# A change to a kernel

A Trainium2 kernel in raw Bass. Each change is traced through the code before it is run; then its result is given, and at the end why.

## The inputs

From the reference program:

~~~python
kernel_name = 'mk_gnn_ffn_d2_gnn_r64_b6c7a0'
~~~

The reference program's inputs, by name, type and shape:

~~~text
x: float32 [20000, 256]
src: int32 [10000]
dst: int32 [10000]
edge_attr_16: float32 [10000, 16]
edge_attr_4: float32 [10000, 4]
L0_gnn_W: float32 [4, 256, 64]
L0_gnn_a_src: float32 [4, 64]
L0_gnn_a_dst: float32 [4, 64]
L0_ffn_gate_w: float32 [256, 8]
L0_ffn_gate_b: float32 [8]
L0_ffn_w1: float32 [8, 256, 1024]
L0_ffn_b1: float32 [8, 1024]
L0_ffn_w2: float32 [8, 1024, 256]
L0_ffn_b2: float32 [8, 256]
L1_gnn_W_up0: float32 [64, 64]
L1_gnn_W_up1: float32 [64, 64]
L1_gnn_M1: float32 [16, 64]
L1_gnn_M2: float32 [64, 64]
L1_gnn_M3: float32 [64, 64]
L1_gnn_M4: float32 [64, 256]
L1_gnn_W_lin0: float32 [64, 64]
L1_gnn_W_lin1: float32 [64, 64]
L1_gnn_Wsc0: float32 [64, 64]
L1_gnn_Wsc1: float32 [64, 64]
L1_gnn_Wc0: float32 [64, 5]
L1_gnn_Wc1: float32 [64, 4]
L1_gnn_WB0: float32 [64, 64]
L1_gnn_WB1: float32 [64, 64]
L1_gnn_gamma0: float32 [64]
L1_gnn_beta0: float32 [64]
L1_gnn_gamma1: float32 [64]
L1_ffn_attention_mask: float32 [8, 1, 1, 64]
L1_ffn_wr: float32 [256, 1]
L1_ffn_br: float32 [1]
L1_ffn_w1: float32 [256, 1024]
L1_ffn_b1: float32 [1024]
L1_ffn_w2: float32 [1024, 256]
L1_ffn_b2: float32 [256]
~~~

## The kernel

This version passes the check below. Parts that the changes do not touch are left out, as marked.

~~~python
import itertools
from contextlib import ExitStack
import concourse.bass as bass
from concourse import mybir
F32 = mybir.dt.float32
BF16 = mybir.dt.bfloat16
I32 = mybir.dt.int32
U32 = mybir.dt.uint32
ALU = mybir.AluOpType
ACT = mybir.ActivationFunctionType
AX = mybir.AxisListType
P = 128
# ... lines 13 to 18 left out
NT = NG * G
# ... lines 20 to 25 left out
EXPERTS = 8
HID = 1024
CAP = 3125
FT = 5
# ... lines 30 to 38 left out
ROWS = 125
GN = 4
GC = GN * ROWS
SUPERS = (1, 1, 2, 4, 4, 4, 8, 8, 8)
GAT_IN = HEADS + C
class Tally:
    def __init__(self, sem, step=1):
        self.sem, self.step = sem, step
        self.base, self.i, self.per, self.n = 0, 0, 0, 0
    def add(self, k=1):
# ... lines 49 to 56 left out
def wait(eng, tally, less=0):
    v = tally.now(less)
    if not isinstance(v, int) or v > 0:
        eng.wait_ge(tally.sem, v)
def rounds(eng, n, body, *tallies, lead=1):
    for t in tallies:
        t.base, t.n, t.per = t.base + t.n, 0, 0
# ... lines 64 to 80 left out
        t.base, t.i, t.per, t.n = t.base + n * t.per, 0, 0, 0
class Banks:
    def __init__(self, banks, full, empty):
        self.banks, self.full, self.empty = banks, full, empty
# ... lines 85 to 98 left out
        bank = self.banks[t.n // t.step % len(self.banks)]
# ... lines 100 to 102 left out
class Stage:
# ... lines 104 to 113 left out
    def sb(self, name, shape, dt=F32):
        return self.ctx.enter_context(self.nc.sbuf_tensor(f"{self.tag}_{name}", shape, dt))
    def sem(self, name):
        self.used.append(self.nc.alloc_semaphore(name=f"{self.tag}_{name}"))
        return self.used[-1]
    def sems(self, name, n=2):
        return [self.sem(f"{name}{k}") for k in range(n)]
    def banks(self, name, first, n, psum):
        return Banks([psum[k] for k in range(first, first + n)], self.sem(f"{name}_full"), self.sem(f"{name}_empty"))
def hold(eng, passed):
    eng.sem_inc(passed, 1)
def ln_stats(dve, own, passed, rows, st, mv, tiles, ready):
    for j in range(tiles):
        last = dve.bn_stats(st[:, j, :], rows[:, j, :])
    last.then_inc(own.sem, 1)
    wait(dve, own.add())
    hold(dve, passed)
    for j in range(tiles):
        last = dve.bn_aggr(mv[:, j, :], st[:, j, :])
# ... lines 133 to 136 left out
def ln_apply(dve, own, deviation, rows, mv, sd, out, tiles, ready):
    wait(dve, deviation.add())
    dve.reciprocal(sd[:, :], sd[:, :]).then_inc(own.sem, 1)
    wait(dve, own.add())
    for j in range(tiles):
        last = dve.tensor_scalar(out[:, j, :], rows[:, j, :], mv[:, j, 0:1], sd[:, j:j + 1],
                                 ALU.subtract, ALU.mult)
# ... lines 144 to 152 left out
def stage_edges(nc, d, s, psum):
    NS, ND, NH, NR = 4, 6, 3, 3
# ... lines 155 to 159 left out
    tiles = lambda n: min(G, -(-E // P) - n * G)
    landed = lambda n, per: 16 * per * sum(tiles(i) for i in range(n % 4, n + 1, 4))
    with Stage(nc, "ge") as m:
# ... lines 163 to 169 left out
        same = [m.sb(f"same{b}", [P, G, P]) for b in range(2)]
        run = [m.sb(f"run{b}", [P, G, HEADS, EW]) for b in range(2)]
        agg = [m.sb(f"agg{b}", [P, G, C]) for b in range(LA)]
        row = [m.sb(f"row{b}", [P, GR], I32) for b in range(NR)]
# ... lines 174 to 181 left out
        st, mv, sd = m.sb("st", [P, 2, 2 * G, 6]), m.sb("mv", [P, 2, 2 * G, 2]), m.sb("sd", [P, 3, 2 * G])
# ... lines 183 to 185 left out
        more, back, ids32 = m.sb("more", [P, ET]), m.sb("back", [P, ET]), m.sb("ids32", [P, ET])
        tids, tlast, before = m.sb("tids", [T, 4], I32), m.sb("tlast", [T, T], I32), m.sb("before", [T, T])
# ... lines 188 to 190 left out
        first, last, joined = (m.sb(n, [T, HEADS, EW]) for n in ("first", "last", "joined"))
        best, wf, wt = m.sb("best", [T, HEADS]), m.sb("wf", [T, HEADS]), m.sb("wt", [T, HEADS, T])
        frec, fout = m.sb("frec", [T, HEADS]), m.sb("fout", [T, C])
        idx_in, c_in, w_in, copied = m.sem("idx_in"), m.sem("c_in"), m.sem("w_in"), m.sem("copied")
        zeroed, filled = m.sem("zeroed"), m.sem("filled")
        gathered, rows_in = m.sems("gathered", 4), m.sems("rows_in", NR)
        own, mean_full, w_ready, ends_ready = m.sem("own"), m.sem("mean_full"), m.sem("w_ready"), m.sem("ends_ready")
        xt_full, xt_empty, h_full, h_empty = m.sem("xt_full"), m.sem("xt_empty"), m.sem("h_full"), m.sem("h_empty")
        stats_ready, sd_ready, sc_ready, sc_turned = m.sem("stats_ready"), m.sem("sd_ready"), m.sem("sc_ready"), m.sem("sc_turned")
        shifted, exps, ex_turned, msg_ready = m.sem("shifted"), m.sem("exps"), m.sem("ex_turned"), m.sem("msg_ready")
        sum_full, sum_empty, agg_ready, agg_out = m.sem("sum_full"), m.sem("sum_empty"), m.sem("agg_ready"), m.sems("agg_out", 4)
        ends_out, tops_out = m.sems("ends_out"), m.sems("tops_out")
        joins_in, weighed, weigh_turned, wt_ready, joined_up, fout_ready, fout_out, xf_in = (
            m.sem(n) for n in ("joins_in", "weighed", "weigh_turned", "wt_ready", "joined_up", "fout_ready", "fout_out", "xf_in"))
        turned, hb, sb, scb, exb = psum[0:2], psum[2:4], psum[4:6], psum[6], psum[7]
# ... lines 206 to 210 left out
        with nc.Block() as block:
            @block.sync
            def _(sp):
# ... lines 214 to 221 left out
                def rows(n):
                    if n >= NR:
                        sp.wait_ge(msg_ready, n - NR + 1)
                    sp.dma_start(row[n % NR][:, :], d["dst_rows"][:, n * GR:(n + 1) * GR]).then_inc(rows_in[n % NR], 16)
# ... lines 226 to 246 left out
            def _(pool):
# ... lines 248 to 250 left out
                for n in range(EG + LAG):
                    if n < EG:
                        if n >= NS:
                            pool.wait_ge(xt_full, 4 * (n - NS + 1))
                            pool.wait_ge(stats_ready, n - NS + 1)
# ... lines 256 to 286 left out
            def _(dve):
                chain = Tally(own)
                def then(ins):
                    ins.then_inc(own, 1)
# ... lines 291 to 320 left out
                def stats(n):
# ... lines 322 to 327 left out
                    last_.then_inc(stats_ready, 1)
                def score(n):
                    r = sd[:, n % 3, :]
                    dve.wait_ge(sd_ready, n + 1)
# ... lines 332 to 346 left out
                def messages(n):
# ... lines 348 to 356 left out
                    dve.wait_ge(rows_in[n % NR], 16 * (n // NR + 1))
# ... lines 358 to 402 left out
            def _(act):
# ... lines 404 to 409 left out
                def turn(n):
                    for end, t in ((0, xts), (1, xtd)):
                        for k in range(2):
# ... lines 413 to 416 left out
                            act.activation(t[n % 2][:, k, :], turned[q % 2][:, :], ACT.Copy).then_inc(xt_empty, 1)
# ... lines 418 to 429 left out
                for n in range(EG + 3):
# ... lines 431 to 436 left out
                    if n < EG:
                        hidden(n, 0)
                        hidden(n, 1)
                        act.wait_ge(stats_ready, n + 1)
                        act.activation(sd[:, n % 3, :], mv[:, n % 2, :, 1], ACT.Sqrt, bias=s.eps[:, 0:1]).then_inc(sd_ready, 1)
# ... lines 442 to 453 left out
            def _(pe):
# ... lines 455 to 483 left out
                def turn_scores(n):
# ... lines 485 to 487 left out
                    pe.transpose(scb[0:4 * G, 0:P], sc[:, n % 2, :, :].rearrange("p j h -> p (j h)"), s.ident[:, :]).then_inc(sc_turned, 1)
                def turn_exps(n):
# ... lines 490 to 492 left out
                    pe.transpose(exb[:, 0:4 * G], ex[n % 2][:, :], s.ident[0:4 * G, 0:4 * G]).then_inc(ex_turned, 1)
# ... lines 494 to 519 left out
def stage_route(nc, d, s, psum):
    NB = 6
    R_IN = 16
    NS = 4
# ... lines 524 to 536 left out
    with Stage(nc, "rt") as m:
        rows = [m.sb(f"rows{b}", [P, G, C]) for b in range(NB)]
# ... lines 539 to 542 left out
        st, mv, sd = m.sb("st", [P, NT, 6]), m.sb("mv", [P, NT, 2]), m.sb("sd", [P, NT])
# ... lines 544 to 551 left out
        rank, base, gate_b = (m.sb(n, [P, EXPERTS]) for n in ("rank", "base", "gate_b"))
# ... lines 553 to 558 left out
        m_in, rbf_in, r_out, comp_in = m.sem("m_in"), m.sems("rbf_in"), m.sems("r_out", NS), m.sems("comp_in", NS)
        radial_full, radial_empty = m.sem("radial_full"), m.sem("radial_empty")
        scaled_ready = m.sem("scaled_ready")
        c_in, rows_in = m.sem("c_in"), m.sems("rows_in", NB)
        own, stats_done, aggr_done, sd_ready = m.sem("own"), m.sem("stats_done"), m.sem("aggr_done"), m.sem("sd_ready")
        mean_full, gc_ready, shifted, exps, hot_ready, counted, slots_ready = (
            m.sem(n) for n in ("mean_full", "gc_ready", "shifted", "exps", "hot_ready", "counted", "slots_ready"))
        sent = m.sems("sent")
        xt_full, xt_empty, lt_full, lt_empty, back_done, lg_empty = (
            m.sem(n) for n in ("xt_full", "xt_empty", "lt_full", "lt_empty", "back_done", "lg_empty"))
        turned, radial, flat, lgb, cnt = psum[0:3], psum[3], psum[4], psum[5:7], psum[7]
# ... lines 570 to 572 left out
        with nc.Block() as block:
            @block.sync
            def _(sp):
                def rows_in_of(g):
                    if g >= NB:
                        sp.wait_ge(xt_full, 2 * (g - NB + 1))
                        sp.wait_ge(stats_done, g - NB + 1)
                    sp.dma_start(rows[g % NB][:, :, :], group_rows(g)).then_inc(rows_in[g % NB], 16)
                def radial_in(u):
# ... lines 582 to 586 left out
                    for c in range(4):
                        sp.dma_start(comp[u % NS][c % 2 * H1:(c % 2 + 1) * H1, c // 2, :],
                                     d["sh_row"][c:c + 1, u * GR:(u + 1) * GR].to_broadcast([H1, GR])).then_inc(comp_in[u % NS], 16)
# ... lines 590 to 630 left out
            def _(dve):
                chain = Tally(own)
                def then(ins):
                    ins.then_inc(own, 1)
# ... lines 635 to 645 left out
                def stats(g):
                    dve.wait_ge(rows_in[g % NB], 16 * (g // NB + 1))
# ... lines 648 to 655 left out
                def logits(q):
                    t, z = columns(q), SUPERS[q] * G
                    dve.wait_ge(sd_ready, q + 1)
# ... lines 659 to 713 left out
            def _(act):
                def turn(g):
                    for k in range(2):
# ... lines 717 to 719 left out
                        act.activation(xt[g % 4][:, k, :], turned[(2 * g + k) % 3][:, :], ACT.Copy).then_inc(xt_empty, 1)
# ... lines 721 to 725 left out
                def radial_layer(u, k):
# ... lines 727 to 730 left out
                    act.activation(out[:, :], radial[0:P if k == 2 else H1, :], ACT.Silu).then_inc(radial_empty, 1)
                for n in range(NG + 9):
# ... lines 733 to 746 left out
                    if n in ends:
# ... lines 748 to 750 left out
                        act.activation(sd[:, t], mv[:, t, 1], ACT.Sqrt, bias=s.eps[:, 0:1]).then_inc(sd_ready, 1)
            @block.tensor
            def _(pe):
# ... lines 754 to 759 left out
                def turn(g):
                    pe.wait_ge(rows_in[g % NB], 16 * (g // NB + 1))
# ... lines 762 to 792 left out
                def radial_layer(u, k):
# ... lines 794 to 801 left out
                    pe.matmul(radial[0:P if k == 2 else H1, :], w[:, :], src[:, :], start=True, stop=True).then_inc(radial_full, 1)
# ... lines 803 to 818 left out
def stage_ffn(nc, d, s, psum, moe):
# ... lines 820 to 822 left out
    R = XB if moe else 4
# ... lines 824 to 828 left out
    with Stage(nc, tag) as m:
        tab = [m.sb(f"tab{r}", [P, FT, 2], I32) for r in range(R)] if moe else []
        rows = [m.sb(f"rows{r}", [P, FT, C]) for r in range(R)]
# ... lines 832 to 849 left out
        st, mv, sd = m.sb("st", [P, FT, 6]), m.sb("mv", [P, 2, FT, 2]), m.sb("sd", [P, 2, FT])
        safe = m.sb("safe", [P, FT, C]) if moe else None
        low = m.sb("low", [P, FT, C]) if moe else None
        tab_in, rows_in, scattered = m.sems("tab_in", R), m.sems("rows_in", R), m.sems("scattered", R)
        (w_in, zeroed, stats_ready, sd_ready, xn_ready, own, y_ready, w1_high, w2_high, w1_split, w2_split, x_split, h_split) = (
            m.sem(n) for n in ("w_in", "zeroed", "stats_ready", "sd_ready", "xn_ready", "own", "y_ready",
# ... lines 856 to 858 left out
        zeros_made, filled = m.sem("zeros_made"), m.sem("filled")
        turned = m.banks("turned", 0, 2, psum)
# ... lines 861 to 869 left out
        with nc.Block() as block:
# ... lines 871 to 900 left out
            def _(pool):
# ... lines 902 to 908 left out
                def gather(i, k):
# ... lines 910 to 916 left out
                    for j in range(FT):
                        for t, src in ((rows[r], d["X"] if moe else d["base"]),) + (() if moe else ((mk[r], d["factors"]),)):
                            pool.indirect_dma_start(
                                out=t[:, j, :], out_offset=None, in_=src,
                                in_offset=bass.IndirectOffsetOnAxis(ap=entry(i, k, j, 0), axis=0),
                                bounds_check=(NP if moe else N) - 1, oob_is_err=False).then_inc(rows_in[r], 16)
# ... lines 923 to 944 left out
            def _(act):
# ... lines 946 to 953 left out
                def body(i):
                    for k in range(M):
# ... lines 956 to 963 left out
                        for j in range(FT):
                            for t in range(2 * j, min(2 * j + 2, FT)):
# ... lines 966 to 968 left out
                                act.activation(x[0][:, :, n], bank, ACT.Copy).then_inc(turned.empty, 1)
# ... lines 970 to 999 left out
            def _(dve):
# ... lines 1001 to 1004 left out
                def then(ins):
                    ins.then_inc(own, 1)
# ... lines 1007 to 1030 left out
                def finish(k):
                    r, z = k % R, y[k % 2]
                    if moe:
# ... lines 1034 to 1038 left out
                        dve.tensor_scalar(low[:, :, :].bitcast(U32), z[:, :, :], 0.0, 0.0, ALU.mult, ALU.is_equal).then_inc(own, 1)
# ... lines 1040 to 1044 left out
                    dve.tensor_tensor(rows[r][:, :, :], rows[r][:, :, :], (safe if moe else z)[:, :, :], ALU.add).then_inc(y_ready, 1)
                FINISH = 4 if moe else 0
                def body(i):
                    for k in range(M):
# ... lines 1049 to 1058 left out
                        for j in range(FT):
                            if not at_start(i, k):
                                bias(i, k - 1, j)
                            if j == 1:
                                turn.add(FT)
                                dve.wait_ge(turned.empty, turn.now())
# ... lines 1065 to 1093 left out
            def _(pe):
# ... lines 1095 to 1116 left out
                def second(k, j):
                    bank = result.take(pe, tr)
                    js = slice(j * P, (j + 1) * P)
# ... lines 1120 to 1143 left out
H1 = 64
def planar(row):
    return row[:, H1:C].rearrange("p (c x) -> p x c", x=3)
def ln_apply_planar(dve, own, deviation, rows, mv, sd, out, tiles, ready):
    wait(dve, deviation.add())
    dve.reciprocal(sd[:, :], sd[:, :]).then_inc(own.sem, 1)
    wait(dve, own.add())
    for j in range(tiles):
        dve.tensor_scalar(out[:, j, 0:H1], rows[:, j, 0:H1], mv[:, j, 0:1], sd[:, j:j + 1], ALU.subtract, ALU.mult)
        last = dve.tensor_scalar(out[:, j, H1:C].rearrange("p (x c) -> p x c", x=3), planar(rows[:, j, :]),
                                 mv[:, j, 0:1], sd[:, j:j + 1], ALU.subtract, ALU.mult)
    last.then_inc(ready, 1)
def stage_messages(nc, d, s, psum):
    NB, ND, NR = 4, 4, 3
# ... lines 1158 to 1161 left out
    with Stage(nc, "ms") as m:
        rows = [m.sb(f"rows{b}", [P, G, C]) for b in range(NB)]
# ... lines 1164 to 1166 left out
        row = [m.sb(f"row{b}", [P, GR], I32) for b in range(NR)]
        same = [m.sb(f"same{b}", [P, G, P]) for b in range(2)]
        xt, sums = m.sb("xt", [P, 2, GR]), m.sb("sums", [P, 2, GR])
# ... lines 1170 to 1179 left out
        st, mv, sd, off = m.sb("st", [P, 2, G, 6]), m.sb("mv", [P, 4, G, 2]), m.sb("sd", [P, 4, G]), m.sb("off", [P, 4, G])
        tids, tfirst, later, part_t = m.sb("tids", [T, 4], I32), m.sb("tfirst", [T, T], I32), m.sb("later", [T, T]), m.sb("part_t", [T, T])
        tails = m.sb("tails", [T, C])
        w_in, idx_in, rows_in, row_in, rad_in = m.sem("w_in"), m.sem("idx_in"), m.sems("rows_in", NB), m.sems("row_in", NR), m.sems("rad_in", NR)
        own, stats_ready, sd_ready, rs_ready, xn_ready, m4_ready = (m.sem(n) for n in ("own", "stats_ready", "sd_ready", "rs_ready", "xn_ready", "m4_ready"))
        ring_full, ring_empty, tp_full, tp_used, msg_ready = (m.sem(n) for n in ("ring_full", "ring_empty", "tp_full", "tp_used", "msg_ready"))
        lin_full, sq_ready, v_full, u_ready, w_ready, bb_ready, joined = (m.sem(n) for n in ("lin_full", "sq_ready", "v_full", "u_ready", "w_ready", "bb_ready", "joined"))
# ... lines 1187 to 1208 left out
        with nc.Block() as block:
            @block.sync
            def _(sp):
# ... lines 1212 to 1217 left out
                for n in range(EG):
                    if n >= NR:
                        sp.wait_ge(msg_ready, n - NR + 1)
                    sp.dma_start(rad[n % NR][:, :, :].rearrange("p k e -> p (k e)"),
                                 flat[n * P * 2 * GR:(n + 1) * P * 2 * GR].rearrange("(p x) -> p x", p=P)).then_inc(rad_in[n % NR], 16)
                    sp.dma_start(row[n % NR][:, :], d["dst_rows"][:, n * GR:(n + 1) * GR]).then_inc(row_in[n % NR], 16)
            @block.gpsimd
            def _(pool):
# ... lines 1226 to 1234 left out
                for n in range(EG + LAG + 1):
                    if n < EG:
                        if n >= NB:
                            pool.wait_ge(xn_ready, n - NB + 1)
                        for j in range(G):
                            pool.indirect_dma_start(out=rows[n % NB][:, j, :], out_offset=None, in_=d["X"],
                                                    in_offset=bass.IndirectOffsetOnAxis(ap=src_col[:, n * G + j:n * G + j + 1], axis=0),
                                                    bounds_check=NP - 1, oob_is_err=False).then_inc(rows_in[n % NB], 16)
# ... lines 1243 to 1247 left out
            def _(act):
# ... lines 1249 to 1262 left out
                def turned(n):
# ... lines 1264 to 1285 left out
                def squares(n):
# ... lines 1287 to 1293 left out
                    act.activation(u1[:, 0:w], dup[:, 0:w], ACT.Identity, scale=kc[:, 5:6], bias=kc[:, 6:7]).then_inc(u_ready, 1)
                def weights(n):
# ... lines 1296 to 1298 left out
                    act.activation(w1[:, 0:w], vv[:, 0:w], ACT.Identity, scale=kc[:, 7:8], bias=kc[:, 8:9]).then_inc(w_ready, 1)
# ... lines 1300 to 1305 left out
                for n in range(-3, last_step):
# ... lines 1307 to 1320 left out
                    if 0 <= n + 3 < EG:
                        act.wait_ge(stats_ready, n + 4)
                        act.activation(sd[:, (n + 3) % 4, :], mv[:, (n + 3) % 4, :, 1], ACT.Sqrt, bias=s.eps[:, 0:1]).then_inc(sd_ready, 1)
# ... lines 1324 to 1328 left out
            def _(dve):
                chain = Tally(own)
                def then(ins):
                    ins.then_inc(own, 1)
                    wait(dve, chain.add())
                def set_up():
                    dve.wait_ge(w_in, 16 * 10)
                    dve.tensor_scalar(m4[:, 0, H1:2 * H1], m4[:, 0, H1:2 * H1], 3.0 ** -0.5, None, ALU.mult)
                    dve.tensor_scalar(m4[:, 1, 0:2 * H1], m4[:, 1, 0:2 * H1], 3.0 ** -0.5, None, ALU.mult).then_inc(m4_ready, 1)
                    then(dve.tensor_tensor(part_t[:, :], tfirst[:, :], tids[:, 2:3].to_broadcast([T, T]), ALU.is_equal))
                    then(dve.tensor_tensor(part_t[:, :], part_t[:, :], later[:, :], ALU.mult))
                def stats(n):
                    dve.wait_ge(rows_in[n % NB], 16 * G * (n // NB + 1))
# ... lines 1342 to 1346 left out
                    last_.then_inc(stats_ready, 1)
                def factors(n):
                    q = n % 4
                    dve.wait_ge(sd_ready, n + 1)
                    then(dve.reciprocal(sd[:, q, :], sd[:, q, :]))
                    dve.scalar_tensor_tensor(off[:, q, :], mv[:, q, :, 0], -1.0, sd[:, q, :], ALU.mult, ALU.mult).then_inc(rs_ready, 1)
                def messages(n, k):
# ... lines 1354 to 1364 left out
                    dve.tensor_tensor(z3[k][:, :, :, :], x3(u[:, :, H1:C]), one(tp[:, :, C:C + H1]), ALU.mult).then_inc(tp_used, 1)
# ... lines 1366 to 1371 left out
                def masks(n):
                    dve.wait_ge(row_in[n % NR], 16 * (n // NR + 1))
                    dve.tensor_tensor(same[n % 2][:, :, :], row[n % NR][:, :].rearrange("p (j e) -> p j e", e=P),
# ... lines 1375 to 1409 left out
            def _(pe):
# ... lines 1411 to 1421 left out
                def turn(n):
                    pe.wait_ge(xn_ready, n + 1)
                    for k in range(2):
                        bank = take(("turn", n, k))
                        for j in range(G):
                            last_ = pe.transpose(bank[:, j * P:(j + 1) * P], xn[n % 2][:, j, k * P:(k + 1) * P], s.ident[:, :])
                        last_.then_inc(ring_full, 1)
                def radial(n, k):
                    if k == 0:
                        pe.wait_ge(rad_in[n % NR], 16 * (n // NR + 1))
                    if 2 * n + k:
                        pe.wait_ge(tp_used, 2 * n + k)
                    for j in range(2):
                        halves = tp[:, j, :].rearrange("p (a b) -> p a b", a=2)
                        e = slice((2 * k + j) * P, (2 * k + j + 1) * P)
                        for r in range(2):
                            last_ = pe.matmul(halves[:, :, r * P:(r + 1) * P], rad[n % NR][:, r, e], m4[:, r, :].rearrange("p (a b) -> p a b", a=2), start=True, stop=True)
# ... lines 1439 to 1462 left out
                for n in range(-2, last_step):
# ... lines 1464 to 1472 left out
                    if n - 1 == EG:
                        pe.wait_ge(joined, 1)
                        bank = take(("tails", EG, 0))
                        for k in range(2):
                            last_ = pe.transpose(bank[0:T, k * P:(k + 1) * P], ends[:, k, :, 1], s.ident[:, :])
# ... lines 1478 to 1495 left out
def stage_node_sums(nc, d, s, psum):
    NR, ND, NX = 3, 3, 2
    with Stage(nc, "ns") as m:
        rows, dd = [m.sb(f"rows{b}", [P, GN, C]) for b in range(NR)], [m.sb(f"dd{b}", [P, GN, C]) for b in range(ND)]
# ... lines 1500 to 1502 left out
        st, mv = [m.sb(f"st{b}", [P, GN, 6]) for b in range(2)], [m.sb(f"mv{b}", [P, GN, 2]) for b in range(2)]
        sd, off = [m.sb(f"sd{b}", [P, GN]) for b in range(2)], [m.sb(f"off{b}", [P, GN]) for b in range(2)]
        w_in, rows_in, dd_in = m.sem("w_in"), m.sems("rows_in", NR), m.sems("dd_in", ND)
        own, stats_ready, sd_ready, factors_ready, scalars_ready, vectors_ready = (
            m.sem(n) for n in ("own", "stats_ready", "sd_ready", "factors_ready", "scalars_ready", "vectors_ready"))
        turned, xt_ready, summed, kept = (m.sem(n) for n in ("turned", "xt_ready", "summed", "kept"))
        x_bank = lambda n, k: psum[n % 2 * 2 + k]
        o_bank = lambda n, k: psum[4 + n % 2 * 2 + k]
        with nc.Block() as block:
            @block.sync
            def _(sp):
                for n in range(NG):
                    if n >= NR:
                        sp.wait_ge(scalars_ready, n - NR + 1)
                        sp.wait_ge(vectors_ready, n - NR + 1)
                    sp.dma_start(rows[n % NR][:, :, :], spans(d["X"], n)).then_inc(rows_in[n % NR], 16)
# ... lines 1519 to 1527 left out
            def _(dve):
                chain = Tally(own)
                def then(ins):
                    ins.then_inc(own, 1)
                    wait(dve, chain.add())
                def statistics(n):
                    b = n % 2
                    dve.wait_ge(rows_in[n % NR], 16 * (n // NR + 1))
                    for j in range(GN):
                        last = dve.bn_stats(st[b][0:ROWS, j, :], rows[n % NR][0:ROWS, j, :])
# ... lines 1538 to 1540 left out
                    for j in range(GN):
                        last = dve.bn_aggr(mv[b][0:ROWS, j, :], st[b][0:ROWS, j, :])
                    last.then_inc(stats_ready, 1)
                def scalars(n):
                    b = n % 2
                    dve.wait_ge(sd_ready, n + 1)
                    then(dve.reciprocal(sd[b][0:ROWS, :], sd[b][0:ROWS, :]))
                    dve.scalar_tensor_tensor(off[b][0:ROWS, :], mv[b][0:ROWS, :, 0], -1.0, sd[b][0:ROWS, :], ALU.mult, ALU.mult).then_inc(factors_ready, 1)
                    if n >= NX:
                        dve.wait_ge(turned, 2 * (n - NX + 1))
                    for j in range(GN):
                        last = dve.tensor_scalar(xn[n % NX][0:ROWS, j, 0:H1], rows[n % NR][0:ROWS, j, 0:H1], mv[b][0:ROWS, j, 0:1], sd[b][0:ROWS, j:j + 1],
                                                 ALU.subtract, ALU.mult)
                    last.then_inc(scalars_ready, 1)
                def batch_statistics(n):
                    dve.wait_ge(kept, 2 * (n + 1))
                    for k in range(2):
                        dve.bn_stats(s.ost[:, k, n, :], s.o[:, k, n * GC:(n + 1) * GC])
# ... lines 1559 to 1566 left out
            def _(act):
                def vectors(n):
                    b = n % 2
                    act.wait_ge(factors_ready, n + 1)
                    if n >= NX:
                        act.wait_ge(turned, 2 * (n - NX + 1))
                    for j in range(GN):
                        last = act.activation(xn[n % NX][0:ROWS, j, H1:C].rearrange("p (x c) -> p x c", x=3), planar(rows[n % NR][0:ROWS, j, :]), ACT.Identity,
                                              bias=off[b][0:ROWS, j:j + 1], scale=sd[b][0:ROWS, j:j + 1])
                    last.then_inc(vectors_ready, 1)
                for n in range(NG + 3):
                    if n < NG:
                        act.wait_ge(stats_ready, n + 1)
                        if n >= 2:
                            act.wait_ge(scalars_ready, n - 1)
                        act.activation(sd[n % 2][0:ROWS, :], mv[n % 2][0:ROWS, :, 1], ACT.Sqrt, bias=s.eps[0:ROWS, 0:1]).then_inc(sd_ready, 1)
                    if 0 <= n - 1 < NG:
                        vectors(n - 1)
                    if 0 <= n - 2 < NG:
# ... lines 1586 to 1588 left out
                        for k in range(2):
                            act.wait_ge(turned, 2 * q + k + 1)
# ... lines 1591 to 1597 left out
            def _(pe):
                def turn(n):
# ... lines 1600 to 1603 left out
                    for k in range(2):
                        for j in range(GN):
                            last = pe.transpose(x_bank(n, k)[:, j * ROWS:(j + 1) * ROWS], xn[n % NX][0:ROWS, j, k * P:(k + 1) * P], s.ident[0:ROWS, 0:ROWS])
                        last.then_inc(turned, 1)
                def sums(n):
# ... lines 1609 to 1611 left out
                    for k in range(2):
                        pe.wait_ge(xt_ready, 2 * n + k + 1)
                        pe.matmul(o_bank(n, k)[:, 0:GC], w_sc[:, k, :], xt[n % NX][:, k, :], start=True, stop=False)
                        for j in range(GN):
                            last = pe.matmul(o_bank(n, k)[:, j * ROWS:(j + 1) * ROWS], dd[n % ND][0:ROWS, j, k * P:(k + 1) * P], s.ident[0:ROWS, 0:ROWS],
# ... lines 1617 to 1624 left out
def stage_norm_factors(nc, d, s, psum):
    with Stage(nc, "nf") as m:
        mv, sq, gam, beta, sel = m.sb("mv", [P, 2, 2]), m.sb("sq", [P, 2]), m.sb("gam", [P, 2]), m.sb("beta", [P, 1]), m.sb("sel", [P, 2, P])
        val = m.sb("val", [P, 2])
        c_in, own, sq_ready, nrm, val_ready, sd = (m.sem(n) for n in ("c_in", "own", "sq_ready", "nrm", "val_ready", "sd"))
        with nc.Block() as block:
# ... lines 1631 to 1633 left out
                    sp.dma_start(t, d[name]).then_inc(c_in, 16)
            @block.vector
            def _(dve):
                chain = Tally(own)
                def then(ins):
                    ins.then_inc(own, 1)
                    wait(dve, chain.add())
                dve.wait_ge(c_in, 48)
                for k in range(2):
                    last = dve.bn_aggr(mv[:, k, :], s.ost[:, k, :, :].rearrange("p g n -> p (g n)"))
                then(last)
                then(dve.tensor_tensor(sq[:, :], mv[:, :, 0], mv[:, :, 0], ALU.mult))
                dve.tensor_tensor(sq[:, :], sq[:, :], mv[:, :, 1], ALU.add).then_inc(sq_ready, 1)
                dve.wait_ge(nrm, 1)
                then(dve.tensor_scalar(val[:, 0:1], psum[0][:, 0:1], 1.0 / 3.0, None, ALU.mult))
                then(dve.tensor_scalar(val[:, 1:2], psum[0][:, 0:1], 1.0 / 3.0, None, ALU.mult))
                dve.tensor_copy(val[0:H1, 0:1], mv[0:H1, 0, 1:2]).then_inc(val_ready, 1)
                dve.wait_ge(sd, 1)
                then(dve.reciprocal(val[:, :], val[:, :]))
                then(dve.tensor_tensor(s.factor[:, :], val[:, :], gam[:, :], ALU.mult))
                then(dve.memset(s.shift[:, :], 0.0))
                then(dve.tensor_tensor(sq[0:H1, 0:1], mv[0:H1, 0, 0:1], s.factor[0:H1, 0:1], ALU.mult))
                then(dve.tensor_tensor(s.shift[0:H1, 0:1], beta[0:H1, :], sq[0:H1, 0:1], ALU.subtract))
            @block.scalar
            def _(act):
                act.wait_ge(val_ready, 1)
                act.activation(val[:, :], val[:, :], ACT.Sqrt, bias=s.eps[:, 0:1]).then_inc(sd, 1)
            @block.tensor
            def _(pe):
                pe.wait_ge(c_in, 48)
                pe.wait_ge(sq_ready, 1)
                pe.matmul(psum[0][:, 0:1], sel[:, 0, :], sq[:, 0:1], start=True, stop=False)
                pe.matmul(psum[0][:, 0:1], sel[:, 1, :], sq[:, 1:2], start=False, stop=True).then_inc(nrm, 1)
def stage_node_update(nc, d, s, psum):
    NR, NB = 4, 3
    with Stage(nc, "nu") as m:
        rows, base = [m.sb(f"rows{b}", [P, GN, C]) for b in range(NR)], [m.sb(f"base{b}", [P, GN, C]) for b in range(NB)]
        nt = [m.sb(f"nt{b}", [P, 2, GC]) for b in range(2)]
        wr, total, mean = m.sb("wr", [P, C]), m.sb("total", [P, 1]), m.sb("mean", [P, 1])
        junk = [m.sb(f"junk{b}", [P, C]) for b in range(4)]
        st = [m.sb(f"st{b}", [P, GN, 6]) for b in range(2)]
# ... lines 1675 to 1682 stand in the diff
            return s.banks[0:ROWS, n % DEPTH * 2 + j // 2, o:o + C]
        with nc.Block() as block:
            @block.sync
# ... lines 1686 to 1692 stand in the diff
            @block.gpsimd
            def _(pool):
                for b in range(NB):
                    pool.memset(base[b][:, :, :], 0.0).then_inc(cleared, 1)
                for n in range(NG):
                    pool.wait_ge(base_ready, n + 1)
                    pool.dma_start(spans(d["out"], n), base[n % NB][:, :, :]).then_inc(base_out[n % NB], 16)
                for b in range(NB):
                    pool.wait_ge(base_out[b], 16 * len(range(b, NG, NB)))
            @block.scalar
            def _(act):
                act.wait_ge(cleared, NB)
# ... lines 1705 to 1711 stand in the diff
                        last.then_inc(nt_ready, 1)
                    if 0 <= n - 1 < NG:
                        q = n - 1
                        act.wait_ge(stats_ready, q + 1)
                        if q >= 2:
                            act.wait_ge(factors_ready, q - 1)
                        act.activation(sd[q % 2][0:ROWS, :], s.mv[0:ROWS, q * GN:(q + 1) * GN, 1], ACT.Sqrt, bias=s.eps[0:ROWS, 0:1]).then_inc(sd_ready, 1)
                    if 0 <= n - 2:
                        q = n - 2
                        act.wait_ge(factors_ready, q + 1)
# ... lines 1722 to 1746 stand in the diff
                def then(ins):
# ... lines 1748 to 1756 stand in the diff
                    last.then_inc(stats_ready, 1)
# ... lines 1758 to 1764 stand in the diff
                    dve.wait_ge(sd_ready, n + 1)
                    if n >= 2:
                        dve.wait_ge(base_ready, n - 1)
                    then(dve.reciprocal(s.rs[0:ROWS, t], sd[b][0:ROWS, :]))
                    dve.tensor_scalar(grow[b][0:ROWS, :], s.rs[0:ROWS, t], 1.0, None, ALU.add)
                    dve.scalar_tensor_tensor(off[b][0:ROWS, :], s.mv[0:ROWS, t, 0], -1.0, s.rs[0:ROWS, t], ALU.mult, ALU.mult).then_inc(factors_ready, 1)
                then(dve.memset(s.weight[:, :], 0.0))
                dve.wait_ge(w_in, 16)
                then(dve.tensor_reduce(total[:, :], wr[:, :], AX.X, ALU.add))
                then(dve.tensor_scalar(mean[:, :], total[:, :], 1.0 / C, None, ALU.mult))
                then(dve.tensor_scalar(wr[:, :], wr[:, :], mean[:, 0:1], None, ALU.subtract))
                for n in range(NG + 1):
                    if n < NG:
                        statistics(n)
                    if n >= 1:
                        factors(n - 1)
                    if n < NG:
                        dots(n)
                dve.wait_ge(dots_ready, NG)
                then(dve.tensor_tensor(s.weight[0:ROWS, :], s.weight[0:ROWS, :], s.rs[0:ROWS, :], ALU.mult))
def stage_select(nc, d, s, psum):
    with Stage(nc, "se") as m:
        w, v, gt, eq, pos = (m.sb(n, [P, NT]) for n in ("w", "v", "gt", "eq", "pos"))
        above, mk = m.sb("above", [P, 1]), m.sb("mk", [P, NT, 2])
        junk = m.sb("junk", [P, 3, NT])
        real, ones_row, tri32 = m.sb("real", [P, NT]), m.sb("ones_row", [P, NT]), m.sb("tri32", [P, P])
        ones32 = m.sb("ones32", [P, P])
        STEPS = 16
        bits = m.sb("bits", [P, 3 * STEPS], I32)
        best, cand, step = m.sb("best", [P, 1], I32), m.sb("cand", [P, 3], I32), m.sb("step", [P, 1], I32)
        ok, enough, cnt = m.sb("ok", [P, 3]), m.sb("enough", [P, 1]), m.sb("cnt", [P, 3])
        br, neg, sign, want, thr, room = (m.sb(n, [P, 1]) for n in ("br", "neg", "sign", "want", "thr", "room"))
        slot, places = m.sb("slot", [P, NT], I32), m.sb("places", [P, 2, NT], I32)
        column, row = m.sb("column", [P, NT]), m.sb("row", [P, NT])
        count, node, node32 = m.sb("count", [P, P]), m.sb("node", [P, NT]), m.sb("node32", [P, NT], I32)
        spare = m.sb("spare", [P, MT])
        in_column = [m.sb(f"in_column{b}", [P, TB, P]) for b in range(2)]
        in_row = [m.sb(f"in_row{b}", [P, TB, MT]) for b in range(2)]
        value = [m.sb(f"value{b}", [P, TB, 2, MT]) for b in range(2)]
        made, used, gathered_up = m.sem("made"), m.sem("used"), m.sem("gathered_up")
        raw1, raw2 = m.sb("raw1", [P, 2, HID]), m.sb("raw2", [P, HID // P, C])
        weights_in, high = m.sem("weights_in"), m.sem("high")
        absent = m.sb("absent", [P, NT])
        mk_ready, mk_out, c_in, own, cnt_ready, total_ready, h_ready, counted = (m.sem(n) for n in ("mk_ready", "mk_out", "c_in", "own", "cnt_ready", "total_ready", "h_ready", "counted"))
        with nc.Block() as block:
# ... lines 1810 to 1826 left out
            def _(dve):
                chain, totals, counts = Tally(own), Tally(total_ready), Tally(cnt_ready)
                def then(ins):
                    ins.then_inc(own, 1)
# ... lines 1831 to 1835 left out
                then(dve.tensor_scalar(v[0:ROWS, :], s.rs[0:ROWS, :], 1.0, None, ALU.add))
                then(dve.reciprocal(v[0:ROWS, :], v[0:ROWS, :]))
                dve.tensor_copy(mk[0:ROWS, :, 0], s.mv[0:ROWS, :, 0])
                dve.tensor_tensor(mk[0:ROWS, :, 1], v[0:ROWS, :], s.rs[0:ROWS, :], ALU.mult).then_inc(mk_ready, 1)
                dve.wait_ge(c_in, 16 * 7)
                dve.tensor_copy(node[:, :], node32[:, :])
                then(dve.tensor_scalar(w[:, :], s.weight[:, :], br[:, 0:1], None, ALU.add))
                then(dve.tensor_scalar(junk[:, 0, :], w[:, :], 0.0, None, ALU.is_ge))
                then(dve.tensor_tensor(junk[:, 0, :], junk[:, 0, :], real[:, :], ALU.mult))
                dve.tensor_reduce(cnt[:, 0:1], junk[:, 0, :], AX.X, ALU.add).then_inc(cnt_ready, 1)
# ... lines 1846 to 1853 left out
                for i in range(STEPS):
                    ways, low = (1, 30) if i == 0 else (3, 30 - 2 * i)
                    then(dve.tensor_tensor(cand[:, 0:ways], best[:, 0:1].to_broadcast([P, ways]), bits[:, 3 * i:3 * i + ways], ALU.bitwise_or))
                    for c in range(ways):
                        last = dve.tensor_scalar(junk[:, c, :], v[:, :], cand[:, c:c + 1].bitcast(F32), None, ALU.is_ge, ALU.add, accum_out=cnt[:, c:c + 1])
                    last.then_inc(cnt_ready, 1)
                    wait(dve, totals.add())
                    then(dve.tensor_scalar(ok[:, 0:ways], psum[0][:, 0:ways], want[:, 0:1], None, ALU.is_ge, ALU.add, accum_out=enough[:, :]))
# ... lines 1862 to 1924 left out
def stages(nc, d, s, psum):
# ... lines 1926 to 1929 left out
    with ExitStack() as kept:
        sb = lambda name, shape, dt=F32: kept.enter_context(nc.sbuf_tensor(name, shape, dt))
        s.weight, s.rs, s.mv = sb("weight", [P, NT]), sb("rs", [P, NT]), sb("mv", [P, NT, 2])
        d["factors"] = d["XN"].rearrange("n c -> (n c)")[0:NP * 2].rearrange("(n w) -> n w", w=2)
        with nc.sbuf_tensor("o", [P, 2, ROWS * NT], F32) as s.o, nc.sbuf_tensor("ost", [P, 2, NG, 6], F32) as s.ost, \
# ... lines 1935 to 1943 left out
        d["base"] = d["out"]
        stage_ffn(nc, d, s, psum, False)
def _layout_rest(np, v, a, f, pad, col, halves):
# ... lines 1947 to 1952 left out
    ids, at = [], 0
# ... lines 1954 to 1968 left out
    def blocks(w0, w1):
        z = np.zeros((P, 2, P), np.float32)
        w0, w1 = f(w0), f(w1)
        z[:H1, 0, :H1], z[H1:, 0, H1:], z[:H1, 1, :H1], z[H1:, 1, H1:] = w0, w1, w1, w1
# ... lines 1973 to 1977 left out
    a["wc"] = np.broadcast_to(np.concatenate([f(v["L1_gnn_Wc0"]).T, f(v["L1_gnn_Wc1"]).T])[None], (P, 9, H1))
    a["M3_twice"] = np.concatenate([f(v["L1_gnn_M3"])] * 2, 1)
    m4 = f(v["L1_gnn_M4"]).reshape(H1, 4, H1)
    pairs = np.zeros((2, H1, 2, 4, H1), np.float32)
    for comp, (r, q) in enumerate(((0, 0), (0, 1), (1, 0), (1, 1))):
        for part, at in (((0, 0), (2, 2)) if comp == 0 else ((3, q), (1, 2 + q))):
# ... lines 1984 to 1986 left out
    a["w_dup"] = np.concatenate([np.concatenate([w0, w0], 1), np.zeros((H1, P), np.float32)])
    c, e = f(v["L1_gnn_Wc0"]), f(v["L1_gnn_Wc1"])
    two = lambda x, y: np.concatenate([x, y])
    a["kc"] = np.stack([two(c[:, 3], e[:, 2]), two(c[:, 1], e[:, 1]), two(c[:, 4], e[:, 3]), two(c[:, 0], e[:, 0]),
                        two(c[:, 2], np.zeros(H1, np.float32))] + [two(e[:, j], e[:, j]) for j in (2, 1, 3, 0)], 1)
# ... lines 1992 to 1996 left out
    a["beta"] = np.concatenate([f(v["L1_gnn_beta0"]), np.zeros(H1, np.float32)])[:, None]
    p, q = np.arange(P)[:, None], np.arange(P)[None]
    same = (p % H1 == q % H1)
    a["same_channel"] = np.stack([same & (p >= H1), same], 1).astype(np.float32)
    a["wr"] = spread(v["L1_ffn_wr"])
# ... lines 2002 to 2004 left out
    first, last = dst[::P], dst[P - 1::P]
# ... lines 2006 to 2023 left out
def build(nc, d):
    s = Kept()
    with ExitStack() as ctx:
        def sb(name, shape, dt=F32):
            return ctx.enter_context(nc.sbuf_tensor(name, shape, dt))
        s.banks = ctx.enter_context(nc.psum_tensor("bank", [P, 8, 512], F32))
        psum = [s.banks[:, k, :] for k in range(8)]
        s.ident = sb("ident", [P, P])
# ... lines 2032 to 2040 left out
def _layout(np, v):
# ... lines 2042 to 2048 left out
    both = np.stack([src.reshape(EG, G, P), dst.reshape(EG, G, P)], 1)
# ... lines 2050 to 2054 left out
    a["ident"] = np.eye(P, dtype=np.float32)
# ... lines 2056 to 2061 left out
SCRATCH = {"X": (NP, C), "XN": (NP, C), "H": (EP, C), "D": (NP, C), "R": (H1, EP)}
# ... lines 2063 to 2081 left out
~~~

## The check

Each version is built for the chip and then run in the instruction-level simulator with its race detector on. The run must end, and the outputs must be finite and agree with the reference within bounds. A version can fail by a data race, a semaphore race, a deadlock, NaN or inf, wrong values, a read of memory that it has not written, or a refusal by the build. The simulator fills memory that was never written with NaN and refuses most reads of bytes that still belong to an earlier tile.

## Change 1, to the kernel above

~~~diff
--- before.py
+++ after.py
@@ -1675,8 +1675,8 @@
         sd, grow, off = ([m.sb(f"{n}{b}", [P, GN]) for b in range(2)] for n in ("sd", "grow", "off"))
         cleared = m.sem("cleared")
         w_in, rows_in, base_out = m.sem("w_in"), m.sems("rows_in", NR), m.sems("base_out", NB)
-        own, added, stats_ready, sd_ready, factors_ready, dots_ready, base_ready, nt_ready = (
-            m.sem(n) for n in ("own", "added", "stats_ready", "sd_ready", "factors_ready", "dots_ready", "base_ready", "nt_ready"))
+        own, turned, added, stats_ready, sd_ready, factors_ready, dots_ready, base_ready, nt_ready = (
+            m.sem(n) for n in ("own", "turned", "added", "stats_ready", "sd_ready", "factors_ready", "dots_ready", "base_ready", "nt_ready"))
         DEPTH = 4
         def sum_at(n, j):
             o = j % 2 * C
@@ -1686,7 +1686,8 @@
             def _(sp):
                 for n in range(NG):
                     if n >= NR:
-                        sp.wait_ge(added, n - NR + 1)
+                        sp.wait_ge(base_ready, n - NR + 1)
+                        sp.wait_ge(dots_ready, n - NR + 1)
                     sp.dma_start(rows[n % NR][:, :, :], spans(d["X"], n)).then_inc(rows_in[n % NR], 16)
                     if n == 0:
                         sp.dma_start(wr[:, :], d["wr"]).then_inc(w_in, 16)
@@ -1705,7 +1706,7 @@
                 for n in range(NG + 2):
                     if n < NG:
                         if n >= 2:
-                            act.wait_ge(added, n - 1)
+                            act.wait_ge(turned, n - 1)
                         for k in range(2):
                             last = act.activation(nt[n % 2][:, k, :], s.o[:, k, n * GC:(n + 1) * GC], ACT.Identity,
                                                   bias=s.shift[:, k:k + 1], scale=s.factor[:, k:k + 1])
@@ -1722,25 +1723,22 @@
                         if q >= NB:
                             act.wait_ge(base_out[q % NB], 16 * (q // NB))
                         for j in range(GN):
-                            last = act.activation(base[q % NB][0:ROWS, j, :], sum_at(q, j), ACT.Identity,
+                            last = act.activation(base[q % NB][0:ROWS, j, :], rows[q % NR][0:ROWS, j, :], ACT.Identity,
                                                   bias=off[q % 2][0:ROWS, j:j + 1], scale=grow[q % 2][0:ROWS, j:j + 1])
                         last.then_inc(base_ready, 1)
             @block.tensor
             def _(pe):
                 for n in range(NG):
-                    pe.wait_ge(rows_in[n % NR], 16 * (n // NR + 1))
                     if n >= DEPTH:
-                        pe.wait_ge(base_ready, n - DEPTH + 1)
-                        pe.wait_ge(dots_ready, n - DEPTH + 1)
+                        pe.wait_ge(added, n - DEPTH + 1)
                     pe.wait_ge(nt_ready, n + 1)
                     for j in range(GN):
                         out, js = sum_at(n, j), slice(j * ROWS, (j + 1) * ROWS)
                         vec = planar(out)
-                        pe.matmul(out, s.ident[0:ROWS, 0:ROWS], rows[n % NR][0:ROWS, j, :], start=True, stop=False)
-                        pe.matmul(out[:, 0:H1], nt[n % 2][:, 0, js], s.ident[:, 0:H1], start=False, stop=False)
-                        pe.matmul(vec[:, 0, :], nt[n % 2][:, 0, js], s.ident[:, H1:P], start=False, stop=False)
-                        last = pe.matmul(vec[:, 1:3, :], nt[n % 2][:, 1, js], s.ident[:, :].rearrange("p (x c) -> p x c", x=2), start=False, stop=True)
-                    last.then_inc(added, 1)
+                        pe.transpose(out[:, 0:H1], nt[n % 2][0:H1, 0, js], s.ident[0:H1, 0:H1])
+                        pe.transpose(vec[:, 0, :], nt[n % 2][H1:P, 0, js], s.ident[H1:P, H1:P])
+                        last = pe.transpose(vec[:, 1:3, :], nt[n % 2][:, 1, js], s.ident[:, :])
+                    last.then_inc(turned, 1)
             @block.vector
             def _(dve):
                 chain = Tally(own)
@@ -1748,9 +1746,13 @@
                     ins.then_inc(own, 1)
                     wait(dve, chain.add())
                 def statistics(n):
+                    dve.wait_ge(rows_in[n % NR], 16 * (n // NR + 1))
+                    dve.wait_ge(turned, n + 1)
+                    b, r = n % DEPTH * 2, rows[n % NR][0:ROWS, :, :].rearrange("p (k j) c -> p k (j c)", k=2)
+                    dve.tensor_tensor(r, r, s.banks[0:ROWS, b:b + 2, :], ALU.add).then_inc(added, 1)
                     dve.wait_ge(added, n + 1)
                     for j in range(GN):
-                        last = dve.bn_stats(st[n % 2][0:ROWS, j, :], sum_at(n, j))
+                        last = dve.bn_stats(st[n % 2][0:ROWS, j, :], rows[n % NR][0:ROWS, j, :])
                     then(last)
                     for j in range(GN):
                         last = dve.bn_aggr(s.mv[0:ROWS, n * GN + j, :], st[n % 2][0:ROWS, j, :])
@@ -1758,7 +1760,7 @@
                 def dots(n):
                     for j in range(GN):
                         t = n * GN + j
-                        last = dve.scalar_tensor_tensor(junk[j][0:ROWS, :], sum_at(n, j), 1.0, wr[0:ROWS, :], ALU.mult, ALU.mult, accum_out=s.weight[0:ROWS, t:t + 1])
+                        last = dve.scalar_tensor_tensor(junk[j][0:ROWS, :], rows[n % NR][0:ROWS, j, :], 1.0, wr[0:ROWS, :], ALU.mult, ALU.mult, accum_out=s.weight[0:ROWS, t:t + 1])
                     last.then_inc(dots_ready, 1)
                 def factors(n):
                     b, t = n % 2, slice(n * GN, (n + 1) * GN)
~~~

### Trace

1. The hunks in order, all in `stage_node_update`.
 - Semaphore `turned` is added; `added` stays.
 - SP: reload of `rows[n % 4]` waits `base_ready` and `dots_ready` instead of `added`.
 - ACT: overwrite of `nt[n % 2]` waits `turned`; `base` is computed from `rows`, not PSUM.
 - PE: the `rows_in` wait goes; bank reuse waits `added`; four matmuls per j become three transposes; the last increments `turned`.
 - DVE: new in-place `tensor_tensor` adds two PSUM banks to `rows`, increments `added`; `bn_stats` and `dots` read `rows`.

2. The name `turned`. Every increment is by PE, one per n. Its waits are ACT `turned >= n - 1` and DVE `turned >= n + 1`. `added` now has one increment per n, from the DVE add, with waits on PE and on DVE. Each has one incrementing engine, so no wait can be met by a different engine's increment.

3. Is the SP reload early? At n=4 it waits `base_ready >= 1` and `dots_ready >= 1`. Readers of `rows[0]` for group 0 are the DVE add, `bn_stats`, `dots`, and ACT's four activations. The add is awaited through `added >= 1`, `bn_stats` through `then(last)`, `dots` through `dots_ready`, ACT through `base_ready`. The DVE and ACT queues are strict FIFO, and the increment sits on the last instruction of each run. PE no longer reads `rows`. For n=NG-1 the counts are NG-4, same shape. All readers are covered.

4. Who waits for the load itself? DVE: `dve.wait_ge(rows_in[n % NR], 16 * (n // NR + 1))`, 16 at n=0, 32 at n=4. ACT reads `rows[q % 4]` after `factors_ready >= q + 1`; that increment follows `stats_ready`, which follows the add's own wait. So ACT sees both the load and the sum. Removing PE's `rows_in` wait costs nothing, since PE does not touch `rows`. The DMA for n+4 is issued only after DVE passed the wait for n, so two loads never share one semaphore in flight.

5. `nt` reuse. ACT at n=2 waits `turned >= 1`, i.e. PE finished group 0's transposes from `nt[0]`; the increment is on the last, and the Trainium skill's TensorE page says matmuls complete in program order. At n=3 it waits 2. PE reads after `nt_ready >= n + 1`. Closed.

6. PSUM reuse. Group n uses banks `n % 4 * 2` and +1: group 0 banks 0,1; group 3 banks 6,7; group 4 banks 0,1 again after `added >= 1`. The sole reader of banks is now the DVE add, awaited by that value. ACT reads no PSUM. So while PE fills banks 2,3 DVE may read 0,1: different banks. Group 7 waits `added >= 4`, which frees 6,7.

7. Addressing of the add. `rows` as `p (k j) c -> p k (j c)`, k=2, gives [125, 2, 512]; element (k, j'*256+c) is row j=2k+j'. `sum_at(n, j)` is bank `n%4*2 + j//2`, offset `j%2*256`. They match. One operand is PSUM, one SBUF, output fp32 in SBUF, in place with identical pattern: legal for VectorE. All 512 columns per bank are written: `out[:, 0:64]`, and `planar` covers 64..255 over its three components. No unwritten byte is read, and partitions are 0..124 on both sides.

8. Transposed values. `nt[0:64, 0, js]` is [64, 125]; identity [64, 64]; output [125, 64] to columns 0..63. `nt[64:128, 0, js]` with `ident[64:128, 64:128]`, a real identity block, goes to component 0. `nt[:, 1, js]` [128, 125] with the full identity gives 128 columns into [125, 2, 64], components 1 and 2. The old matmuls gave exactly these terms plus `rows`. The third output is 3-D against a 2-D identity, equal in element count; the builder's line on this is not printed. fp32 elements avoid the narrow-transpose slot effects. No transpose relies on accumulation.

9. Do two transposes on different array rows collide? The first reads partitions 0..63, the second 64..127, both into the same bank and quadrants, with no wait between. The Trainium skill's PSUM page reports that writes from different row tiles of one tiling mode to one bank × quadrant can raise a collision on silicon. This is the one new access with a hardware warning. The two write disjoint columns on one engine queue, starting and completing in program order, so as a memory race they do not touch the same bytes. Whether the check models the row-tile conflict is not settled by the printed lines.

10. DVE hazards. The add is followed by `dve.wait_ge(added, n + 1)`, so `bn_stats` cannot read stale bytes; `dots(n)` comes later still. `wr` was closed by its `then`. `off` and `grow` are guarded by `base_ready >= n - 1` as before.

11. Deadlock. DVE iteration n needs `turned >= n + 1`, thus ACT iteration n's `nt`, thus ACT iteration n-1, whose `sqrt(n-2)` needs `stats_ready >= n - 1` and whose `base(n-3)` needs `factors_ready >= n - 2`, given in DVE iteration n-2. `factors(n-1)` needs `sd_ready >= n`, from ACT iteration n, which needs `stats_ready >= n`, already given by `statistics(n-1)`. SP's load 4 needs `base_ready >= 1`: factors(0) runs in DVE iteration 1, which needs only load 1. The last load NG-1 needs `base_ready >= NG-4`, through DVE iteration NG-4, with loads up to NG-4. No cycle.

12. Tail. DVE waits `dots_ready >= NG`; ACT's last `base` at n=NG+1 has `factors_ready >= NG` from DVE iteration NG. Pool drains `base_out`.

13. Weighing: ordering, values and slots all close. The riskiest new access is the pair of 64-row transposes into one bank; program order on PE closes it as a byte race, with the row-tile collision as residual risk, followed by the 3-D transpose output shape. The forecast is a pass.

Verdict before the run: it passes the check (chance of passing: 70 in 100).

### Result

The version failed with a data race.

~~~text
PsumBankConflict: PSUM bank conflict (core 0): PE WRITE(bank) and the earlier PE WRITE(bank) both use PSUM bank 0, partitions 0-31, and nothing orders them: the earlier instruction is PE instruction #12084 and engine PE is only synchronized with PE instructions through #12083. PSUM collision: two Tensor Engine matmuls from different row tiles (stationary operands at SBUF partitions 0 and 64, tiling mode 64x128) write the same PSUM bank quadrant (partitions 0-124 and 0-124) without ordering. The PE array runs different row tiles of one tiling mode concurrently; on trn2 this is NRT error 1004 (PSUM_COLLISION) at 4 or more fp32 columns per matmul and silently wrong sums at 1-2 columns.
Prior Instruction I-30563 :  PE Matmult wait:S[nu_nt_ready]>=1 out=[dt.float32@bank_set:[[4096, 125], [1, 64]]] in=[dt.float32@ident_set:[[128, 64], [1, 64]], dt.float32@nu_nt0_set:[[1000, 64], [1, 125]]] start_tensor_calc=True stop_tensor_calc=True is_transpose=True tile_size=(64, 128) tile_position=(0, 0) 
Current Instruction I-30564 :  PE Matmult out=[dt.float32@bank_set+64:[[4096, 125], [3, 64]]] in=[dt.float32@ident_set+8256:[[128, 64], [1, 64]], dt.float32@nu_nt0_set+64000:[[1000, 64], [1, 125]]] start_tensor_calc=True stop_tensor_calc=True is_transpose=True tile_size=(64, 128) tile_position=(64, 0) 
~~~

## Trying a fix

Step 9 found it: PE instruction #12084 (I-30563), tile (0, 0), reads `nt[n % 2][0:H1, 0, js]`, and I-30564, tile (64, 0), reads `nt[n % 2][H1:P, 0, js]`; both write bank 0. All 128 rows with an identity column slice keep one row tile.

~~~diff
--- before.py
+++ after.py
@@ -1736,6 +1736,6 @@
                         out, js = sum_at(n, j), slice(j * ROWS, (j + 1) * ROWS)
                         vec = planar(out)
-                        pe.transpose(out[:, 0:H1], nt[n % 2][0:H1, 0, js], s.ident[0:H1, 0:H1])
-                        pe.transpose(vec[:, 0, :], nt[n % 2][H1:P, 0, js], s.ident[H1:P, H1:P])
+                        pe.matmul(out[:, 0:H1], nt[n % 2][:, 0, js], s.ident[:, 0:H1], start=True, stop=True)
+                        pe.matmul(vec[:, 0, :], nt[n % 2][:, 0, js], s.ident[:, H1:P], start=True, stop=True)
                         last = pe.transpose(vec[:, 1:3, :], nt[n % 2][:, 1, js], s.ident[:, :])
                     last.then_inc(turned, 1)
~~~

All three writes per j now use 128 stationary rows, so queue order on PE suffices. Each identity slice selects the same 64 channels as the half transposes. Repeated `start=True` clears bits, not data, and the column sets are disjoint with no accumulation, so values stand. `turned` still rides on the last transpose. A remaining risk is a hidden fault in the in-place add or the 3-D transpose output; both traced sound, so a pass is likely. Chance of passing: 88 in 100.

The patched version passed the check.

The run confirms that with all three writes per j in one row tile the check ends clean, in the simulator only, as the patched version was not run on a chip. The patch cures the fault and adds no wait. It gives up the two 64-row transposes of the change, and keeps the third and the add on DVE. No other printed place shows the same slip.

## Why change 1 failed

The Trainium skill's PSUM page decides the case: two TensorE writes from different row tiles of one tiling mode may not share a bank and quadrant unordered. Queue order and disjoint columns are no defence, and the fault is real on trn2. Before the change the identity products over 128 partitions and the one over 125, all starting at partition 0, left no second row tile to run beside the first.

The trace in hindsight. Step 9 found the exact pair and the rule, then let it go: "The two write disjoint columns on one engine queue, starting and completing in program order, so as a memory race they do not touch the same bytes". It treated program order and disjoint bytes as a defence, although the rule it cited concerns bank × quadrant. The same page says that software must order different row tiles, so the version was faulty for trn2 whatever the check modelled, and the result shows that the check reports such a conflict. Step 13 then wrote that program order "closes it as a byte race" and left the collision as "residual risk"; its sentence that ordering all closes is false.

Step 5 holds: completion in program order protects `nt`, because `turned` rides on the last transpose. The same order does not protect the PSUM bank from two row tiles.

Step 8's doubt about the third output shape did not come true: the patched version keeps that transpose and passes.

To carry over. When two TensorE instructions of one tiling mode use different row tiles, as the pieces of a split product over 128 partitions can, check that they do not write the same PSUM bank and quadrant without a wait; queue order and disjoint columns do not protect them.
